# Hand-synchronised kernel for cross-attention-style FFN plus top-2 MoE, with five engine streams and split-precision float32r matmuls

A Trainium2 kernel in raw Bass, reviewed for correctness before it was run.

## The reference

~~~python
import numpy as np
import jax
import jax.numpy as jnp
def _softmax(x, axis=-1):
    return jax.nn.softmax(x, axis=axis)
def _gelu(x):
    return jax.nn.gelu(x, approximate=True)
def _silu(x):
    return jax.nn.silu(x)
def _sigmoid(x):
    return jax.nn.sigmoid(x)
def _layernorm(x, axis=-1, eps=1e-05):
    m = jnp.mean(x, axis=axis, keepdims=True)
    v = jnp.var(x, axis=axis, keepdims=True)
    return (x - m) / jnp.sqrt(v + eps)
def _scatter_add(tgt, idx, src, axis=0):
    return tgt.at[idx].add(src)
def _segment_sum(src, seg, n):
    return jax.ops.segment_sum(src, seg, n)
kernel_name = 'mk_xattn_ffn_d1_seqx_r8_ab7498'
def setup_inputs(seed: int=0):
    np.random.seed(seed)
    _w = jnp.asarray
    def _rec_inputs():
        import jax
        import jax.numpy as jnp
        _rk = jax.random.key(seed)
        x = -0.0003929 + 0.9999 * jax.random.normal(jax.random.fold_in(_rk, 1), (16, 128, 128), jnp.float32)
        _lenS = 128 - jax.random.randint(jax.random.fold_in(_rk, 7), (16,), 0, max(1, 128 // 4) + 1, jnp.int32)
        _lenS2 = 77 - jax.random.randint(jax.random.fold_in(_rk, 8), (16,), 0, max(1, 77 // 4) + 1, jnp.int32)
        _ctx_1024P = jax.random.normal(jax.random.fold_in(_rk, 11), (16, 16, 128), jnp.float32)
        _ctx_1024c = jax.random.dirichlet(jax.random.fold_in(_rk, 511), 0.3 * jnp.ones((16,), jnp.float32), (16, 77))
        _ctx_1024t = jnp.einsum('bsk,bkd->bsd', _ctx_1024c, _ctx_1024P)
        _ctx_1024t = _ctx_1024t * jax.lax.rsqrt(jnp.mean(jnp.square(_ctx_1024t)) + 1e-12) * 0.953939
        ctx_1024 = -3.05549e-07 + 0.0199987 * (_ctx_1024t + 0.3 * jax.random.normal(jax.random.fold_in(_rk, 611), (16, 77, 128), jnp.float32))
        return (x, ctx_1024)
    x, ctx_1024 = _rec_inputs()
    def _L0_xattn_setup():
        import jax, jax.numpy as jnp
        import numpy as np
        E, T, H, F = (8, 256, 128, 512)
        key = jax.random.key(seed)
        k1, k2, k3 = jax.random.split(key, 3)
        x = jax.random.normal(k1, (E, T, H), dtype=jnp.float32)
        w1 = jax.random.normal(k2, (E, F, H), dtype=jnp.float32) * 0.02
        w2 = jax.random.normal(k3, (E, F, H), dtype=jnp.float32) * 0.02
        return {'x': x, 'w1': w1, 'w2': w2}
    _L0_xattn_all = _L0_xattn_setup()
    _L0_xattn_in = {k: v for k, v in _L0_xattn_all.items() if k in ()}
    del _L0_xattn_all
    def _L0_ffn_setup():
        import jax, jax.numpy as jnp
        import numpy as np
        H = 128
        M = 64
        E = 16
        TOP_K = 2
        SCALE = 2.5
        NORM_TOPK = True
        B, S = (1, 128)
        def _moe(x, gate_w, w_gate, w_up, w_down, ws_gate, ws_up, ws_down):
            T = x.shape[0]
            shared = jax.nn.silu(x @ ws_gate) * (x @ ws_up) @ ws_down
            scores = jax.nn.sigmoid(x.astype(jnp.float32) @ gate_w.T.astype(jnp.float32))
            topk_w, topk_idx = jax.lax.top_k(scores, TOP_K)
            if NORM_TOPK and TOP_K > 1:
                topk_w = topk_w / (topk_w.sum(-1, keepdims=True) + 1e-20)
            topk_w = topk_w * SCALE
            route = jnp.zeros((T, E), topk_w.dtype).at[jnp.arange(T)[:, None], topk_idx].set(topk_w)
            g = jnp.einsum('th,ehm->etm', x, w_gate)
            u = jnp.einsum('th,ehm->etm', x, w_up)
            eo = jnp.einsum('etm,emh->eth', jax.nn.silu(g) * u, w_down)
            routed = jnp.einsum('te,eth->th', route.astype(x.dtype), eo)
            return routed + shared
        key = jax.random.key(seed)
        ks = jax.random.split(key, 8)
        std = 0.02
        return {'hidden_states': jax.random.normal(ks[0], (B, S, H), jnp.float32), 'gate_w': jax.random.normal(ks[1], (E, H), jnp.float32) * std, 'w_gate': jax.random.normal(ks[2], (E, H, M), jnp.float32) * std, 'w_up': jax.random.normal(ks[3], (E, H, M), jnp.float32) * std, 'w_down': jax.random.normal(ks[4], (E, M, H), jnp.float32) * std, 'ws_gate': jax.random.normal(ks[5], (H, M), jnp.float32) * std, 'ws_up': jax.random.normal(ks[6], (H, M), jnp.float32) * std, 'ws_down': jax.random.normal(ks[7], (M, H), jnp.float32) * std}
    _L0_ffn_all = _L0_ffn_setup()
    _L0_ffn_in = {k: v for k, v in _L0_ffn_all.items() if k in ('gate_w', 'w_gate', 'w_up', 'w_down', 'ws_gate', 'ws_up', 'ws_down')}
    del _L0_ffn_all
    return {'x': x, 'ctx_1024': ctx_1024, 'L0_ffn_gate_w': _L0_ffn_in['gate_w'], 'L0_ffn_w_gate': _L0_ffn_in['w_gate'], 'L0_ffn_w_up': _L0_ffn_in['w_up'], 'L0_ffn_w_down': _L0_ffn_in['w_down'], 'L0_ffn_ws_gate': _L0_ffn_in['ws_gate'], 'L0_ffn_ws_up': _L0_ffn_in['ws_up'], 'L0_ffn_ws_down': _L0_ffn_in['ws_down']}
def reference(x, ctx_1024, L0_ffn_gate_w, L0_ffn_w_gate, L0_ffn_w_up, L0_ffn_w_down, L0_ffn_ws_gate, L0_ffn_ws_up, L0_ffn_ws_down):
    import jax
    import jax.numpy as jnp
    def _L0_xattn_ref(x, w1, w2):
        import jax, jax.numpy as jnp
        import numpy as np
        E, T, H, F = (8, 256, 128, 512)
        h = jnp.einsum('eth,efh->etf', x, w1)
        a = jax.nn.gelu(h, approximate=True)
        return jnp.einsum('etf,efh->eth', a, w2)
    def _L0_ffn_ref(hidden_states, gate_w, w_gate, w_up, w_down, ws_gate, ws_up, ws_down):
        import jax, jax.numpy as jnp
        import numpy as np
        H = 128
        M = 64
        E = 16
        TOP_K = 2
        SCALE = 2.5
        NORM_TOPK = True
        B, S = (1, 128)
        def _moe(x, gate_w, w_gate, w_up, w_down, ws_gate, ws_up, ws_down):
            T = x.shape[0]
            shared = jax.nn.silu(x @ ws_gate) * (x @ ws_up) @ ws_down
            scores = jax.nn.sigmoid(x.astype(jnp.float32) @ gate_w.T.astype(jnp.float32))
            topk_w, topk_idx = jax.lax.top_k(scores, TOP_K)
            if NORM_TOPK and TOP_K > 1:
                topk_w = topk_w / (topk_w.sum(-1, keepdims=True) + 1e-20)
            topk_w = topk_w * SCALE
            route = jnp.zeros((T, E), topk_w.dtype).at[jnp.arange(T)[:, None], topk_idx].set(topk_w)
            g = jnp.einsum('th,ehm->etm', x, w_gate)
            u = jnp.einsum('th,ehm->etm', x, w_up)
            eo = jnp.einsum('etm,emh->eth', jax.nn.silu(g) * u, w_down)
            routed = jnp.einsum('te,eth->th', route.astype(x.dtype), eo)
            return routed + shared
        b, s, h = hidden_states.shape
        x = hidden_states.reshape(-1, h)
        out = _moe(x, gate_w, w_gate, w_up, w_down, ws_gate, ws_up, ws_down)
        return out.reshape(b, s, h)
    x = x + _L0_xattn_ref(_layernorm(x, axis=-1), ctx_1024, ctx_1024)
    x = x + _L0_ffn_ref(_layernorm(x, axis=-1), L0_ffn_gate_w, L0_ffn_w_gate, L0_ffn_w_up, L0_ffn_w_down, L0_ffn_ws_gate, L0_ffn_ws_up, L0_ffn_ws_down)
    return x
_drawn_inputs = setup_inputs
def setup_inputs(seed=0):
    import zlib
    import numpy as np
    out = dict(_drawn_inputs(seed))
    spreads = {}
    factors = {'L0_ffn_gate_w': 8.0,
     'L0_ffn_w_gate': 7.88,
     'L0_ffn_w_up': 7.844,
     'L0_ffn_w_down': 7.826,
     'L0_ffn_ws_gate': 8.0,
     'L0_ffn_ws_up': 8.0,
     'L0_ffn_ws_down': 8.0}
    for name, (base, spread) in spreads.items():
        noise = np.random.default_rng([zlib.crc32(name.encode()), seed]).standard_normal(out[name].shape)
        drawn = base * np.exp(spread * noise) if base else spread * noise
        out[name] = jnp.asarray(drawn.astype(out[name].dtype))
    for name, factor in factors.items():
        out[name] = (out[name] * factor).astype(out[name].dtype)
    return out
~~~

## The kernel

A first version; none has passed the check yet.

The kernel normalises x, runs a GELU block against the context as weights, adds the residual, normalises again, and applies a 16-expert top-2 MoE with a shared expert. The batch is handled as four groups of four sequences. Stage one of later groups overlaps the second layernorm and routing of group 0, and the MoE is then software-pipelined over nine slots per group in a loop. Expert matmuls use float32r high and low parts in three products. Routing weights reach the PE as three bf16 parts spread by a 0/1 matrix. All ordering uses explicit semaphores, with PSUM banks reused across phases.

~~~python
from contextlib import ExitStack
import concourse.bass as bass
from concourse import mybir
def xattn_moe_kernel(nc, x, ctx_kv, gate_w, w_gate, w_up, w_down, ws_gate, ws_up, ws_down, out):
    f32 = mybir.dt.float32
    f32r = mybir.dt.float32r
    bf16 = mybir.dt.bfloat16
    ALU = mybir.AluOpType
    ACT = mybir.ActivationFunctionType
    B, S, H = x.shape
    C = ctx_kv.shape[1]
    E, _, M = w_gate.shape
    GB = 4
    NG = B // GB
    T = GB * S
    PAIRS = E // 2
    SLOTS = PAIRS + 1
    ABUF = 4
    EPS = 1e-5
    TOPK_EPS = 1e-20
    ROUTE_SCALE = 2.5
    TOP = 2
    ABSENT = -3.0
    RPARTS = 3
    BN6, BN2 = 6, 2
    MAX8 = 8
    es = ExitStack()
    with es:
        def sb(name, shape, dt):
            return es.enter_context(nc.sbuf_tensor(name, shape, dt))
        def psum(name):
            return es.enter_context(nc.psum_tensor(name, [128, 512], f32))
        def sem(name):
            return es.enter_context(nc.semaphore(name))
        xs = sb("xs", [S, B, H], f32)
        cs = sb("cs", [C, B, H], f32)
        xn1 = sb("xn1", [S, B, H], f32)
        xn1T = sb("xn1T", [H, 2, GB, S], f32)
        csT = sb("csT", [H, 2, GB, C], f32)
        gel = sb("gel", [C, 2, GB, S], f32)
        xn2 = sb("xn2", [S, GB, H], f32)
        xn2T = sb("xn2T", [H, T], f32)
        xH = sb("xH", [H, B * S], f32r)
        xL = sb("xL", [H, B * S], f32r)
        wraw = sb("wraw", [H, 3, E * M], f32)
        wH = sb("wH", [H, 3, E * M], f32r)
        wL = sb("wL", [H, 3, E * M], f32r)
        shraw = sb("shraw", [H, 2 * M], f32)
        shH = sb("shH", [H, 2 * M], f32r)
        shL = sb("shL", [H, 2 * M], f32r)
        shd = sb("shd", [128, H], f32)
        gwr = sb("gwr", [E, H], f32)
        gwT = sb("gwT", [H, E], f32)
        silu_s = sb("silu_s", [128, 2, T], f32)
        gated = sb("gated", [128, 2, T], f32)
        act = sb("act", [128, ABUF, T], f32)
        actH = sb("actH", [128, ABUF, T], f32r)
        actL = sb("actL", [128, ABUF, T], f32r)
        sh_silu = sb("sh_silu", [128, T], f32)
        sh_act = sb("sh_act", [128, T], f32)
        yT = sb("yT", [H, T], f32)
        st1 = sb("st1", [S, B, BN6], f32)
        mv1 = sb("mv1", [S, B, BN2], f32)
        rs1 = sb("rs1", [S, B], f32)
        ve1 = sb("ve1", [S, B], f32)
        nb1 = sb("nb1", [S, B], f32)
        st2 = sb("st2", [S, GB, BN6], f32)
        mv2 = sb("mv2", [S, GB, BN2], f32)
        rs2 = sb("rs2", [S, GB], f32)
        ve2 = sb("ve2", [S, GB], f32)
        mhalf = sb("mhalf", [S, B], f32)
        SC = E + MAX8 - TOP
        score = sb("score", [S, GB, SC], f32)
        top8 = sb("top8", [S, GB, MAX8], f32)
        top2 = sb("top2", [S, GB, MAX8], f32)
        picked = sb("picked", [S, GB, SC], f32)
        rsum = sb("rsum", [S, GB], f32)
        rinv = sb("rinv", [S, GB], f32)
        r0 = sb("r0", [S, GB, E], f32)
        r1 = sb("r1", [S, GB, E], f32)
        r2 = sb("r2", [S, GB, E], f32)
        r3 = sb("r3", [S, GB, E], f32)
        rparts = sb("rparts", [S, GB, RPARTS * E], bf16)
        routeT = sb("routeT", [RPARTS * E, T], bf16)
        spread = sb("spread", [RPARTS * E, PAIRS, 2, M], bf16)
        identf = sb("identf", [128, 128], f32)
        identb = sb("identb", [128, 128], bf16)
        pG = [psum("pG0"), psum("pG1")]
        pU = [psum("pU0"), psum("pU1")]
        pR = psum("pR")
        pY = psum("pY")
        pA = psum("pA")
        pB = psum("pB")
        ld_x = [sem(f"ld_x{g}") for g in range(NG)]
        ld_c = [sem(f"ld_c{g}") for g in range(NG)]
        ld_gw = sem("ld_gw")
        ld_sh = sem("ld_sh")
        ld_shd = sem("ld_shd")
        ld_w = [sem(f"ld_w{i}") for i in range(3)]
        pool_seq = sem("pool_seq")
        dve_seq = sem("dve_seq")
        ident_ok = sem("ident_ok")
        spread_ok = sem("spread_ok")
        score_pad = sem("score_pad")
        mv1_ok = sem("mv1_ok")
        rs1_ok = sem("rs1_ok")
        xn1_ok = sem("xn1_ok")
        xn1_ps = sem("xn1_ps")
        ct_ps = sem("ct_ps")
        xn1T_ok = sem("xn1T_ok")
        csT_ok = sem("csT_ok")
        gw_ps = sem("gw_ps")
        gwT_ok = sem("gwT_ok")
        h_ps = sem("h_ps")
        gel_ok = sem("gel_ok")
        att_ps = sem("att_ps")
        x1_ok = sem("x1_ok")
        whi_ok = sem("whi_ok")
        wlo_ok = sem("wlo_ok")
        mv2_ok = sem("mv2_ok")
        rs2_ok = sem("rs2_ok")
        xn2_ok = sem("xn2_ok")
        xn2_ps = sem("xn2_ps")
        xn2T_ok = sem("xn2T_ok")
        xH_ok = sem("xH_ok")
        xL_ok = sem("xL_ok")
        lg_ps = sem("lg_ps")
        score_ok = sem("score_ok")
        rp_ok = sem("rp_ok")
        rt_ps = sem("rt_ps")
        rt_ok = sem("rt_ok")
        gate_ps = sem("gate_ps")
        up_ps = sem("up_ps")
        r_ps = sem("r_ps")
        silu_ok = sem("silu_ok")
        gated_ok = sem("gated_ok")
        act_ok = sem("act_ok")
        actH_ok = sem("actH_ok")
        actL_ok = sem("actL_ok")
        y_ps = sem("y_ps")
        yT_ok = sem("yT_ok")
        yt_ps = sem("yt_ps")
        y_ok = sem("y_ok")
        st_out = sem("st_out")
        xn1T_v = [xn1T[:, i] for i in range(2)]
        csT_v = [csT[:, i] for i in range(2)]
        gel_v = [gel[:, i] for i in range(2)]
        def bcast(ap2, n):
            return ap2.unsqueeze(2).to_broadcast([S, GB, n])
        block = es.enter_context(nc.Block())
        @block.sync
        def _(sp):
            for g in range(NG):
                b0 = g * GB
                sp.dma_start(xs[:, b0:b0 + GB, :], x[b0:b0 + GB].rearrange("b s h -> s b h")).then_inc(ld_x[g], 16)
                sp.dma_start(cs[:, b0:b0 + GB, :], ctx_kv[b0:b0 + GB].rearrange("b s h -> s b h")).then_inc(ld_c[g], 16)
                if g == 0:
                    sp.dma_start(gwr[:, :], gate_w).then_inc(ld_gw, 16)
                    sp.dma_start(shraw[:, 0:M], ws_gate).then_inc(ld_sh, 16)
                    sp.dma_start(shraw[:, M:2 * M], ws_up).then_inc(ld_sh, 16)
                    sp.dma_start(shd[M:2 * M, :], ws_down).then_inc(ld_shd, 16)
            def store(g):
                sp.wait_ge(y_ok, g + 1)
                sp.dma_start(out[bass.ds(g * GB, GB)].rearrange("b s h -> s b h"),
                             xs[:, bass.ds(g * GB, GB), :]).then_inc(st_out, 16)
            with sp.Fori(0, NG) as g:
                store(g)
            sp.wait_ge(st_out, 16 * NG)
        @block.gpsimd
        def _(pool):
            seq = [0]
            def chain(ins):
                seq[0] += 1
                ins.then_inc(pool_seq, 1)
                pool.wait_ge(pool_seq, seq[0])
            chain(pool.memset(identf[:, :], 0.0))
            pool.affine_select(out=identf[:, :], in_=identf[:, :], compare_op=ALU.not_equal, fill=1.0, base=0,
                               pattern=[[-1, 128]], channel_multiplier=1).then_inc(ident_ok, 1)
            pool.memset(mhalf[:, :], -0.5)
            def rstd(var, ve, rs, n, ready, at, done):
                pool.wait_ge(ready, at)
                chain(pool.tensor_scalar(ve, var, EPS, None, op0=ALU.add))
                pool.tensor_tensor(rs, ve, mhalf[:, 0:n], ALU.pow).then_inc(done, 1)
            rstd(mv1[:, 0:GB, 1], ve1[:, 0:GB], rs1[:, 0:GB], GB, mv1_ok, 1, rs1_ok)
            chain(pool.memset(identb[:, :], 0.0))
            pool.affine_select(out=identb[:, :], in_=identb[:, :], compare_op=ALU.not_equal, fill=1.0, base=0,
                               pattern=[[-1, 128]], channel_multiplier=1).then_inc(ident_ok, 1)
            pool.wait_ge(mv1_ok, 2)
            chain(pool.tensor_scalar(ve1[:, GB:B], mv1[:, GB:B, 1], EPS, None, op0=ALU.add))
            chain(pool.tensor_tensor(rs1[:, GB:B], ve1[:, GB:B], mhalf[:, GB:B], ALU.pow))
            chain(pool.tensor_tensor(nb1[:, GB:B], mv1[:, GB:B, 0], rs1[:, GB:B], ALU.mult))
            chain(pool.tensor_scalar(nb1[:, GB:B], nb1[:, GB:B], -1.0, None, op0=ALU.mult))
            for g in range(1, NG):
                for b in range(g * GB, (g + 1) * GB):
                    last = pool.tensor_scalar(xn1[:, b, :], xs[:, b, :], rs1[:, b:b + 1], nb1[:, b:b + 1],
                                              op0=ALU.mult, op1=ALU.add)
                last.then_inc(xn1_ok, 1)
            def w_lo(lo, raw, hi, n):
                pool.wait_ge(whi_ok, n)
                pool.tensor_tensor(lo, raw, hi.bitcast(f32), ALU.subtract).then_inc(wlo_ok, 1)
            w_lo(shL[:, :], shraw[:, :], shH[:, :], 1)
            w_lo(wL[:, 0], wraw[:, 0], wH[:, 0], 2)
            w_lo(wL[:, 1], wraw[:, 1], wH[:, 1], 3)
            def x_lo(g):
                pool.wait_ge(xH_ok, g + 1)
                pool.tensor_tensor(xL[:, bass.ds(g * T, T)], xn2T[:, :], xH[:, bass.ds(g * T, T)].bitcast(f32),
                                   ALU.subtract).then_inc(xL_ok, 1)
            def ln2_rstd(g):
                rstd(mv2[:, :, 1], ve2[:, :], rs2[:, :], GB, mv2_ok, g + 1, rs2_ok)
            def act_lo(g, k):
                i = (k - 1) % ABUF
                pool.wait_ge(actH_ok, g * PAIRS + k)
                pool.tensor_tensor(actL[:, i], act[:, i], actH[:, i].bitcast(f32), ALU.subtract).then_inc(actL_ok, 1)
            ln2_rstd(0)
            chain(pool.memset(spread[:, :, :, :], 0.0))
            for c in range(RPARTS):
                last = pool.affine_select(out=spread[:, :, :, :], in_=spread[:, :, :, :], compare_op=ALU.not_equal,
                                          fill=1.0, base=-c * E, pattern=[[-2, PAIRS], [-1, 2], [0, M]],
                                          channel_multiplier=1)
                if c < RPARTS - 1:
                    chain(last)
            last.then_inc(spread_ok, 1)
            x_lo(0)
            w_lo(wL[:, 2], wraw[:, 2], wH[:, 2], 4)
            act_lo(0, 1)
            def slots(g, nxt):
                for k in range(3, SLOTS):
                    act_lo(g, k - 1)
                    if nxt and k == 3:
                        pool_ln2(g + 1)
                    if nxt and k == 5:
                        x_lo(g + 1)
                act_lo(g, SLOTS - 1)
                if nxt:
                    act_lo(g + 1, 1)
            seq_at = seq[0]
            def pool_ln2(g):
                pool.wait_ge(mv2_ok, g + 1)
                pool.tensor_scalar(ve2[:, :], mv2[:, :, 1], EPS, None, op0=ALU.add).then_inc(pool_seq, 1)
                pool.wait_ge(pool_seq, g + seq_at)
                pool.tensor_tensor(rs2[:, :], ve2[:, :], mhalf[:, 0:GB], ALU.pow).then_inc(rs2_ok, 1)
            with pool.Fori(0, NG - 1) as g:
                slots(g, True)
            slots(NG - 1, False)
        @block.scalar
        def _(a):
            a.dma_start(wraw[:, 0].rearrange("h (e m) -> h e m", m=M), w_gate.rearrange("e h m -> h e m"))\
                .then_inc(ld_w[0], 16)
            a.dma_start(wraw[:, 1].rearrange("h (e m) -> h e m", m=M), w_up.rearrange("e h m -> h e m"))\
                .then_inc(ld_w[1], 16)
            a.dma_start(wraw[:, 2].rearrange("p (q h) -> p q h", h=H),
                        w_down.rearrange("(q e) m h -> (e m) q h", e=2)).then_inc(ld_w[2], 16)
            def evac(g):
                a.wait_ge(ct_ps, g + 1)
                a.copy(csT_v[g % 2], pU[g % 2][:, 0:GB * C].rearrange("h (b c) -> h b c", c=C)).then_inc(csT_ok, 1)
                a.wait_ge(xn1_ps, g + 1)
                a.copy(xn1T_v[g % 2], pG[g % 2][:, :].rearrange("h (b s) -> h b s", s=S)).then_inc(xn1T_ok, 1)
            def gelu(g):
                a.wait_ge(h_ps, g + 1)
                a.activation(gel_v[g % 2], pY[0:C, :].rearrange("c (b s) -> c b s", s=S),
                             ACT.Gelu_apprx_tanh).then_inc(gel_ok, 1)
            evac(0)
            gelu(0)
            for g in range(1, NG):
                evac(g)
                gelu(g)
                if g == 1:
                    a.wait_ge(gw_ps, 1)
                    a.copy(gwT[:, :], pB[:, 0:E]).then_inc(gwT_ok, 1)
                    a.wait_ge(ld_sh, 32)
                    a.copy(shH[:, :], shraw[:, :]).then_inc(whi_ok, 1)
                    for i in range(2):
                        a.wait_ge(ld_w[i], 16)
                        a.copy(wH[:, i], wraw[:, i]).then_inc(whi_ok, 1)
            def x_hi(g):
                a.wait_ge(xn2T_ok, g + 1)
                a.copy(xH[:, bass.ds(g * T, T)], xn2T[:, :]).then_inc(xH_ok, 1)
            def sigmoid(g):
                a.wait_ge(lg_ps, g + 1)
                a.activation(score[:, :, 0:E], pB[:, 0:GB * E].rearrange("s (b e) -> s b e", e=E),
                             ACT.Sigmoid).then_inc(score_ok, 1)
            def silu(g, k):
                a.wait_ge(gate_ps, g * SLOTS + k + 1)
                if k == 0:
                    a.activation(sh_silu[M:2 * M, :], pU[0][0:M, :], ACT.Silu).then_inc(silu_ok, 1)
                else:
                    i = (k - 1) % 2
                    a.activation(silu_s[:, i], pG[i][:, :], ACT.Silu).then_inc(silu_ok, 1)
            def act_hi(g, k):
                i = (k - 1) % ABUF
                a.wait_ge(act_ok, g * PAIRS + k)
                a.copy(actH[:, i], act[:, i]).then_inc(actH_ok, 1)
            def y_copy(g):
                a.wait_ge(y_ps, g + 1)
                a.copy(yT[:, :], pY[:, :]).then_inc(yT_ok, 1)
            x_hi(0)
            sigmoid(0)
            silu(0, 0)
            silu(0, 1)
            a.wait_ge(ld_w[2], 16)
            a.copy(wH[:, 2], wraw[:, 2]).then_inc(whi_ok, 1)
            act_hi(0, 1)
            silu(0, 2)
            def slots(g, nxt):
                for k in range(3, SLOTS):
                    act_hi(g, k - 1)
                    if nxt and k == 6:
                        sigmoid(g + 1)
                    silu(g, k)
                    if nxt and k == 5:
                        x_hi(g + 1)
                if nxt:
                    act_hi(g, SLOTS - 1)
                    silu(g + 1, 0)
                    silu(g + 1, 1)
                    y_copy(g)
                    act_hi(g + 1, 1)
                    silu(g + 1, 2)
                else:
                    act_hi(g, SLOTS - 1)
                    y_copy(g)
            with a.Fori(0, NG - 1) as g:
                slots(g, True)
            slots(NG - 1, False)
        @block.vector
        def _(v):
            seq = [0]
            def chain(ins, base=None):
                seq[0] += 1
                ins.then_inc(dve_seq, 1)
                v.wait_ge(dve_seq, seq[0] if base is None else base + seq[0])
            v.memset(score[:, :, E:SC], ABSENT)
            v.memset(top2[:, :, TOP:MAX8], ABSENT).then_inc(score_pad, 1)
            def ln_apply(dst, src, mv, rs):
                return v.tensor_scalar(dst, src, mv, rs, op0=ALU.subtract, op1=ALU.mult)
            def ln1_stats(b0, b1):
                for b in range(b0, b1):
                    if b % GB == 0:
                        v.wait_ge(ld_x[b // GB], 16)
                    last = v.bn_stats(st1[:, b, :], xs[:, b, :])
                chain(last)
                for b in range(b0, b1):
                    last = v.bn_aggr(mv1[:, b, :], st1[:, b, :])
                last.then_inc(mv1_ok, 1)
            ln1_stats(0, GB)
            v.wait_ge(rs1_ok, 1)
            v.wait_ge(mv1_ok, 1)
            for b in range(GB):
                last = ln_apply(xn1[:, b, :], xs[:, b, :], mv1[:, b, 0:1], rs1[:, b:b + 1])
            last.then_inc(xn1_ok, 1)
            ln1_stats(GB, B)
            def residual(g):
                v.wait_ge(att_ps, g + 1)
                sl = xs[:, g * GB:(g + 1) * GB, :]
                v.tensor_tensor(sl, pR[:, :].rearrange("s (b h) -> s b h", h=H), sl, ALU.add).then_inc(x1_ok, 1)
            def ln2_stats(g, ch):
                for b in range(GB):
                    last = v.bn_stats(st2[:, b, :], xs[:, bass.ds(g * GB + b, 1), :])
                ch(last)
                for b in range(GB):
                    last = v.bn_aggr(mv2[:, b, :], st2[:, b, :])
                last.then_inc(mv2_ok, 1)
            def ln2_apply(g):
                v.wait_ge(rs2_ok, g + 1)
                for b in range(GB):
                    last = ln_apply(xn2[:, b, :], xs[:, bass.ds(g * GB + b, 1), :], mv2[:, b, 0:1], rs2[:, b:b + 1])
                last.then_inc(xn2_ok, 1)
            def ln2_evac(g):
                v.wait_ge(xn2_ps, g + 1)
                v.tensor_copy(xn2T[:, :], pA[:, :]).then_inc(xn2T_ok, 1)
            def route_a(g, ch):
                v.wait_ge(score_ok, g + 1)
                for b in range(GB):
                    last = v.max(top8[:, b, :], score[:, b, 0:E])
                ch(last)
                ch(v.tensor_copy(top2[:, :, 0:TOP], top8[:, :, 0:TOP]))
                v.scalar_tensor_tensor(rsum[:, :], top8[:, :, 0], TOPK_EPS, top8[:, :, 1], op0=ALU.add, op1=ALU.add)
                for b in range(GB):
                    last = v.match_replace(picked[:, b, :], top2[:, b, :], score[:, b, :], ABSENT)
                ch(last)
                v.reciprocal(rinv[:, :], rsum[:, :])
                ch(v.tensor_scalar(r0[:, :, :], picked[:, :, 0:E], 0.0, ROUTE_SCALE, op0=ALU.is_lt, op1=ALU.mult))
            def route_b(g, ch):
                ch(v.tensor_tensor(r1[:, :, :], score[:, :, 0:E], r0[:, :, :], ALU.mult))
                ch(v.tensor_tensor(r2[:, :, :], r1[:, :, :], bcast(rinv[:, :], E), ALU.mult))
                ch(v.tensor_copy(rparts[:, :, 0:E], r2[:, :, :]))
                ch(v.tensor_tensor(r3[:, :, :], r2[:, :, :], rparts[:, :, 0:E], ALU.subtract))
                ch(v.tensor_copy(rparts[:, :, E:2 * E], r3[:, :, :]))
                v.tensor_tensor(rparts[:, :, 2 * E:3 * E], r3[:, :, :], rparts[:, :, E:2 * E],
                                ALU.subtract).then_inc(rp_ok, 1)
            def route_evac(g):
                v.wait_ge(rt_ps, g + 1)
                v.tensor_copy(routeT[:, :], pA[0:RPARTS * E, 0:T // 2].bitcast(bf16)).then_inc(rt_ok, 1)
            def gate_up(g, k):
                v.wait_ge(silu_ok, g * SLOTS + k + 1)
                if k == 0:
                    v.tensor_tensor(sh_act[M:2 * M, :], pU[0][M:2 * M, :], sh_silu[M:2 * M, :],
                                    ALU.mult).then_inc(gated_ok, 1)
                else:
                    i = (k - 1) % 2
                    v.wait_ge(up_ps, g * PAIRS + k)
                    v.tensor_tensor(gated[:, i], pU[i][:, :], silu_s[:, i], ALU.mult).then_inc(gated_ok, 1)
            def apply_route(g, k):
                i, j = (k - 1) % 2, (k - 1) % ABUF
                v.wait_ge(r_ps, g * PAIRS + k)
                v.wait_ge(gated_ok, g * SLOTS + k + 1)
                v.tensor_tensor(act[:, j], pR[:, :], gated[:, i], ALU.mult).then_inc(act_ok, 1)
            def out_add(g):
                v.wait_ge(yt_ps, g + 1)
                sl = xs[:, bass.ds(g * GB, GB), :]
                v.tensor_tensor(sl, pB[:, :].rearrange("s (b h) -> s b h", h=H), sl, ALU.add).then_inc(y_ok, 1)
            residual(0)
            v.wait_ge(x1_ok, 1)
            ln2_stats(0, chain)
            residual(1)
            ln2_apply(0)
            residual(2)
            residual(3)
            ln2_evac(0)
            v.wait_ge(score_pad, 1)
            route_a(0, chain)
            route_b(0, chain)
            gate_up(0, 0)
            route_evac(0)
            gate_up(0, 1)
            apply_route(0, 1)
            gate_up(0, 2)
            apply_route(0, 2)
            v.wait_ge(x1_ok, NG)
            before = seq[0]
            PER = 10
            def slots(g, nxt):
                seq[0] = before
                def ch(ins):
                    chain(ins, g * PER)
                for k in range(3, SLOTS):
                    if nxt and k == 3:
                        ln2_stats(g + 1, ch)
                    if nxt and k == 4:
                        ln2_apply(g + 1)
                    if nxt and k == 5:
                        ln2_evac(g + 1)
                    if nxt and k == 7:
                        route_a(g + 1, ch)
                    if nxt and k == 8:
                        route_b(g + 1, ch)
                        assert seq[0] == before + PER, seq[0] - before
                    gate_up(g, k)
                    apply_route(g, k)
                if nxt:
                    gate_up(g + 1, 0)
                    route_evac(g + 1)
                    gate_up(g + 1, 1)
                    apply_route(g + 1, 1)
                    gate_up(g + 1, 2)
                    apply_route(g + 1, 2)
                out_add(g)
            with v.Fori(0, NG - 1) as g:
                slots(g, True)
            slots(NG - 1, False)
        @block.tensor
        def _(pe):
            def transposes1(g):
                pe.wait_ge(ld_c[g], 16)
                if g >= 2:
                    pe.wait_ge(csT_ok, g - 1)
                    pe.wait_ge(xn1T_ok, g - 1)
                for b in range(GB):
                    last = pe.transpose(pU[g % 2][:, b * C:(b + 1) * C], cs[:, g * GB + b, :], identf[0:C, 0:C])
                last.then_inc(ct_ps, 1)
                pe.wait_ge(xn1_ok, g + 1)
                for b in range(GB):
                    last = pe.transpose(pG[g % 2][:, b * S:(b + 1) * S], xn1[:, g * GB + b, :], identf[:, :])
                last.then_inc(xn1_ps, 1)
            def attend(g):
                pe.wait_ge(csT_ok, g + 1)
                pe.wait_ge(xn1T_ok, g + 1)
                if g >= 1:
                    pe.wait_ge(gel_ok, g)
                for b in range(GB):
                    last = pe.matmul(pY[0:C, b * S:(b + 1) * S], csT_v[g % 2][:, b, :], xn1T_v[g % 2][:, b, :],
                                     start=True, stop=True)
                last.then_inc(h_ps, 1)
            def attend_out(g):
                pe.wait_ge(gel_ok, g + 1)
                if g >= 1:
                    pe.wait_ge(x1_ok, g)
                for b in range(GB):
                    last = pe.matmul(pR[:, b * H:(b + 1) * H], gel_v[g % 2][:, b, :], cs[:, g * GB + b, :],
                                     start=True, stop=True)
                last.then_inc(att_ps, 1)
            def ln2_transposes(g):
                pe.wait_ge(xn2_ok, g + 1)
                for b in range(GB):
                    last = pe.transpose(pA[:, b * S:(b + 1) * S], xn2[:, b, :], identf[:, :])
                last.then_inc(xn2_ps, 1)
            def logits(g):
                pe.wait_ge(xn2T_ok, g + 1)
                for b in range(GB):
                    last = pe.matmul(pB[:, b * E:(b + 1) * E], xn2T[:, b * S:(b + 1) * S], gwT[:, :],
                                     start=True, stop=True)
                last.then_inc(lg_ps, 1)
            def route_transposes(g):
                pe.wait_ge(rp_ok, g + 1)
                pAb = pA[0:RPARTS * E, 0:T // 2].bitcast(bf16)
                for b in range(GB):
                    last = pe.transpose(pAb[:, b * S:(b + 1) * S], rparts[:, b, :], identb[:, :])
                last.then_inc(rt_ps, 1)
            def three(dst, hi, lo, g):
                th, tl = xH[:, bass.ds(g * T, T)], xL[:, bass.ds(g * T, T)]
                pe.matmul(dst, hi, th, start=True, stop=False)
                pe.matmul(dst, hi, tl, start=False, stop=False)
                return pe.matmul(dst, lo, th, start=False, stop=True)
            def up_gate(g, k, waits=True):
                if k == 0:
                    if waits:
                        pe.wait_ge(gated_ok, g * SLOTS - 1)
                    pe.wait_ge(xL_ok, g + 1)
                    three(pU[0][:, :], shH[:, :], shL[:, :], g).then_inc(gate_ps, 1)
                    return
                q, i = k - 1, (k - 1) % 2
                c0 = q * 2 * M
                if k >= 2:
                    pe.wait_ge(gated_ok, g * SLOTS + k - 1)
                three(pG[i][:, :], wH[:, 0, c0:c0 + 2 * M], wL[:, 0, c0:c0 + 2 * M], g).then_inc(gate_ps, 1)
                if k == 1:
                    pe.wait_ge(gated_ok, g * SLOTS + 1)
                three(pU[i][:, :], wH[:, 1, c0:c0 + 2 * M], wL[:, 1, c0:c0 + 2 * M], g).then_inc(up_ps, 1)
            def spread_route(g, k, waits=True):
                if k == 1:
                    pe.wait_ge(rt_ok, g + 1)
                if waits:
                    pe.wait_ge(act_ok, g * PAIRS + k - 1)
                pe.matmul(pR[:, :], spread[:, k - 1].rearrange("e a m -> e (a m)"), routeT[:, :],
                          start=True, stop=True).then_inc(r_ps, 1)
            def down(g, k, waits=True):
                if k == 0:
                    pe.wait_ge(gated_ok, g * SLOTS + 1)
                    if waits:
                        pe.wait_ge(yT_ok, g)
                    pe.matmul(pY[:, :], shd[M:2 * M, :], sh_act[M:2 * M, :], start=True, stop=False)
                    return
                i, c0 = (k - 1) % ABUF, (k - 1) * H
                dH, dL = wH[:, 2, c0:c0 + H], wL[:, 2, c0:c0 + H]
                pe.wait_ge(actH_ok, g * PAIRS + k)
                pe.matmul(pY[:, :], dH, actH[:, i], start=False, stop=False)
                pe.matmul(pY[:, :], dL, actH[:, i], start=False, stop=False)
                pe.wait_ge(actL_ok, g * PAIRS + k)
                last = pe.matmul(pY[:, :], dH, actL[:, i], start=False, stop=(k == SLOTS - 1))
                if k == SLOTS - 1:
                    last.then_inc(y_ps, 1)
            def out_transposes(g):
                pe.wait_ge(yT_ok, g + 1)
                for b in range(GB):
                    last = pe.transpose(pB[:, b * H:(b + 1) * H], yT[:, b * S:(b + 1) * S], identf[:, :])
                last.then_inc(yt_ps, 1)
            pe.wait_ge(ident_ok, 1)
            transposes1(0)
            attend(0)
            transposes1(1)
            attend_out(0)
            pe.wait_ge(ld_gw, 16)
            pe.transpose(pB[:, 0:E], gwr[:, :], identf[0:E, 0:E]).then_inc(gw_ps, 1)
            attend(1)
            transposes1(2)
            attend_out(1)
            attend(2)
            transposes1(3)
            attend_out(2)
            ln2_transposes(0)
            attend(3)
            pe.wait_ge(gwT_ok, 1)
            logits(0)
            attend_out(3)
            pe.wait_ge(ident_ok, 2)
            pe.wait_ge(spread_ok, 1)
            pe.wait_ge(wlo_ok, 1)
            up_gate(0, 0, waits=False)
            route_transposes(0)
            pe.wait_ge(wlo_ok, 3)
            up_gate(0, 1)
            pe.wait_ge(x1_ok, NG)
            spread_route(0, 1, waits=False)
            up_gate(0, 2)
            spread_route(0, 2)
            pe.wait_ge(ld_shd, 16)
            down(0, 0, waits=False)
            pe.wait_ge(wlo_ok, 4)
            def slots(g, nxt):
                for k in range(3, SLOTS):
                    up_gate(g, k)
                    spread_route(g, k)
                    if nxt and k == 4:
                        ln2_transposes(g + 1)
                    if nxt and k == 5:
                        logits(g + 1)
                    if nxt and k == 8:
                        route_transposes(g + 1)
                    down(g, k - 2)
                if nxt:
                    up_gate(g + 1, 0)
                    down(g, SLOTS - 2)
                    up_gate(g + 1, 1)
                    spread_route(g + 1, 1)
                    down(g, SLOTS - 1)
                    up_gate(g + 1, 2)
                    spread_route(g + 1, 2)
                    out_transposes(g)
                    down(g + 1, 0)
                else:
                    down(g, SLOTS - 2)
                    down(g, SLOTS - 1)
                    out_transposes(g)
            with pe.Fori(0, NG - 1) as g:
                slots(g, True)
            slots(NG - 1, False)
_INS = ["x", "ctx_1024", "L0_ffn_gate_w", "L0_ffn_w_gate", "L0_ffn_w_up", "L0_ffn_w_down", "L0_ffn_ws_gate",
        "L0_ffn_ws_up", "L0_ffn_ws_down"]
_OUT = (16, 128, 128)
def kernel(**inputs):
    import numpy as np
    import concourse.bacc as bacc
    from concourse import mybir as mb
    from concourse.bass_utils import run_bass_kernel_spmd
    nc = bacc.Bacc("TRN2", target_bir_lowering=False, num_devices=1)
    arrays, args = {}, []
    for name in _INS:
        a = np.ascontiguousarray(inputs[name])
        arrays[f"in_{name}_dram"] = a
        args.append(nc.dram_tensor(f"in_{name}_dram", a.shape, mb.dt.from_np(a.dtype), kind="ExternalInput").ap())
    args.append(nc.dram_tensor("out_dram", _OUT, mb.dt.float32, kind="ExternalOutput").ap())
    xattn_moe_kernel(nc, *args)
    r = run_bass_kernel_spmd(nc, [arrays], core_ids=[0])
    return r.results[0]["out_dram"]
~~~

## The check

The check is the build for the chip, then a run in the instruction-level simulator with its race detector on. The run must end, and the outputs must be finite and agree with the reference within bounds. The ways it can end:

A. it passes
B. a data race: two accesses to the same memory (SBUF, PSUM or DRAM) that nothing orders, a PSUM bank conflict among them
C. a semaphore race: a wait that different increments can meet, or an increment or clear that is not ordered with a wait and can change what the wait sees
D. deadlock or hang: instructions wait on each other for ever, whether the build finds the cycle, the simulator stops, or the run times out
E. NaN or inf turns up in an output or on the way
F. wrong values: finite, but they differ from the reference by more than the check allows
G. a read of memory that was never written or still holds another tile's data, or an access out of bounds
H. the build refuses the kernel: no space, an operand or instruction that the hardware rules do not allow, or a check of the builder such as low-precision accumulation
I. the chip stops the program with an error

## The review, before the run

**Riskiest place: the straight-line prologue, where PE and VectorE interleave stage one of group 3 with stage two of group 0.**

PE issues `attend_out(2)`, `ln2_transposes(0)`, `attend(3)`, `pe.wait_ge(gwT_ok, 1)`, `logits(0)`, `attend_out(3)`. VectorE issues `residual(1)`, `ln2_apply(0)`, `residual(2)`, `residual(3)`, `ln2_evac(0)`.

- `logits(0)` starts with `pe.wait_ge(xn2T_ok, g + 1)`, so it needs `xn2T_ok` at 1. The only increment of `xn2T_ok` is in `ln2_evac`.
- On VectorE, `ln2_evac(0)` stands after `residual(3)`, which starts with `v.wait_ge(att_ps, g + 1)`, so it needs `att_ps` at 4.
- `att_ps` is raised once per `attend_out`. The fourth raise is `attend_out(3)`, which PE issues after `logits(0)`.

PE therefore waits for VectorE to pass `residual(3)`, while VectorE waits for PE to pass `logits(0)`. The Trainium skill's page "TensorE: Matmul & The Clock Gate" says that only LDWEIGHTS is pulled ahead and that matmuls run in program order. No reordering breaks the cycle.

**Is the cycle reached?** The earlier waits can all be met.
- `attend_out(2)` needs `gel_ok` 3 and `x1_ok` 2, which `residual(0)` and `residual(1)` supply.
- `ln2_apply(0)` needs `rs2_ok` 1. Pool gives it after `w_lo` 1 to 3, and ScalarE raises `whi_ok` to 3 in its `g == 1` step.
- `residual(2)` needs `att_ps` 3, which is available.
- `ln2_transposes(0)` needs `xn2_ok` 1, and `attend(3)` needs `csT_ok` 4 and `gel_ok` 3. All are available.
- PE then stops with `xn2T_ok` at 0, and VectorE stops with `att_ps` at 3. ScalarE finishes `gelu(3)` and stops in `x_hi(0)`. Pool stops in `x_lo(0)`. SP never sees `y_ok`.

Moving `ln2_evac(0)` ahead of `residual(3)`, or `attend_out(3)` ahead of `logits(0)`, would remove the cycle.

**Checked and found sound**
- `xn1_ok` is raised by VectorE once and then by Pool. Pool first waits `mv1_ok` 2, which VectorE raises after its own `xn1_ok`, so the increments are ordered.
- In stage one, pU and pG reuse is covered by `csT_ok`/`xn1T_ok` at `g - 1`, pR by `x1_ok`, and pY by `gel_ok`.
- `csT` and `gel` double buffers: the overwrite for group 2 waits on a PE increment that follows the group 0 read.
- pG and pU in the slots: `gated_ok >= g * SLOTS + k - 1` is exactly slot k-2. Slot 0 waits `g * SLOTS - 1`, which covers slot 7 of the previous group.
- pA alternates between ln2 and route transposes, covered by `rt_ok` and `xn2T_ok`. pB reuse follows from VectorE and ScalarE order.
- VectorE chain: 1 + 4 + 5 = 10 increments per trip, equal to `PER`; `before` is 12.
- Pool chain: `seq_at` is 11, and the first looped increment makes 12, which equals `g + seq_at` for argument 1.
- `match_replace`: six ABSENT values meet six padded columns, so only the two winners turn negative.
- Layouts: w_down merges `(e m)` evenly, shared gate and up land on partitions 0–63 and 64–127, and the spread matrix picks expert 2q + a.
- Space: eight PSUM banks are used, and the SBUF total is well below the limit.
- Numerics: the hi/lo products and the three bf16 routing parts keep close to fp32 accuracy.

**Smaller doubt:** `ln2_stats` and `ln2_apply` pair a `[S,1,H]` source from `bass.ds(g * GB + b, 1)` with two-dimensional outputs. A strict shape check in the builder could refuse that before any run.

Chances: A 2%, B 3%, C 2%, D 83%, E 1%, F 1%, G 1%, H 6%, I 1%.

Forecast: D

## The result

The version deadlocked.

~~~text
DeadlockException: Deadlock detected!
simulate(): machine quiescent with 35 timeline(s) still parked — deadlock:
  core 0 I-1252: parked on SemWait { wait: SyncWait { sync_type: semaphore, id: 157, ant_name: Some("y_ok"), wait_mode: sem_ge_reg, wait_value: None, wait_reg: Some("SP_tmp_69") }, receive_overhead_ns: 0 }
  core 0 I-1279: parked on DeviceAcquire { device: Engine { engine: Activation, component: WAIT_STAGE }, role: OTHER, parts: DeviceParts { mask: 65535, mode: 0 } }
  core 0 I-1280: parked on DeviceAcquire { device: Engine { engine: Activation, component: WAIT_STAGE }, role: OTHER, parts: DeviceParts { mask: 65535, mode: 0 } }
  core 0 I-150: parked on SemWait { wait: SyncWait { sync_type: semaphore, id: 139, ant_name: Some("xH_ok"), wait_mode: sem_ge_imm, wait_value: Some(1), wait_reg: None }, receive_overhead_ns: 35 }
  core 0 I-152: parked on DeviceAcquire { device: Engine { engine: Pool, component: WAIT_STAGE }, role: OTHER, parts: DeviceParts { mask: 65535, mode: 0 } }
  core 0 I-154: parked on DeviceAcquire { device: Engine { engine: Pool, component: WAIT_STAGE }, role: OTHER, parts: DeviceParts { mask: 65535, mode: 0 } }
  core 0 I-156: parked on DeviceAcquire { device: Engine { engine: Pool, component: WAIT_STAGE }, role: OTHER, parts: DeviceParts { mask: 65535, mode: 0 } }
  core 0 I-270: parked on SemWait { wait: SyncWait { sync_type: semaphore, id: 138, ant_name: Some("xn2T_ok"), wait_mode: sem_ge_imm, wait_value: Some(1), wait_reg: None }, receive_overhead_ns: 8 }
  core 0 I-272: parked on DeviceAcquire { device: Engine { engine: Activation, component: WAIT_STAGE }, role: OTHER, parts: DeviceParts { mask: 65535, mode: 0 } }
  core 0 I-274: parked on DeviceAcquire { device: Engine { engine: Activation, component: WAIT_STAGE }, role: OTHER, parts: DeviceParts { mask: 65535, mode: 0 } }
  core 0 I-276: parked on DeviceAcquire { device: Engine { engine: Activation, component: WAIT_STAGE }, role: OTHER, parts: DeviceParts { mask: 65535, mode: 0 } }
  core 0 I-278: parked on DeviceAcquire { device: Engine { engine: Activation, component: WAIT_STAGE }, role: OTHER, parts: DeviceParts { mask: 65535, mode: 0 } }
  core 0 I-280: parked on DeviceAcquire { device: Engine { engine: Activation, component: WAIT_STAGE }, role: OTHER, parts: DeviceParts { mask: 65535, mode: 0 } }
  core 0 I-282: parked on DeviceAcquire { device: Engine { engine: Activation, component: WAIT_STAGE }, role: OTHER, parts: DeviceParts { mask: 65535, mode: 0 } }
[cut]
~~~

## The repair

A later version passed the same check. Against the failing version:

~~~diff
--- before.py
+++ after.py
@@ -68,6 +68,7 @@
         mv2 = sb("mv2", [S, GB, BN2], f32)
         rs2 = sb("rs2", [S, GB], f32)
         ve2 = sb("ve2", [S, GB], f32)
+        epsc = sb("epsc", [S, GB], f32)
         mhalf = sb("mhalf", [S, B], f32)
         SC = E + MAX8 - TOP
         score = sb("score", [S, GB, SC], f32)
@@ -80,7 +81,7 @@
         r1 = sb("r1", [S, GB, E], f32)
         r2 = sb("r2", [S, GB, E], f32)
         r3 = sb("r3", [S, GB, E], f32)
-        rparts = sb("rparts", [S, GB, RPARTS * E], bf16)
+        rparts = sb("rparts", [S, GB, 128], bf16)
         routeT = sb("routeT", [RPARTS * E, T], bf16)
         spread = sb("spread", [RPARTS * E, PAIRS, 2, M], bf16)
         identf = sb("identf", [128, 128], f32)
@@ -176,7 +177,8 @@
             chain(pool.memset(identf[:, :], 0.0))
             pool.affine_select(out=identf[:, :], in_=identf[:, :], compare_op=ALU.not_equal, fill=1.0, base=0,
                                pattern=[[-1, 128]], channel_multiplier=1).then_inc(ident_ok, 1)
-            pool.memset(mhalf[:, :], -0.5)
+            pool.memset(epsc[:, :], EPS)
+            chain(pool.memset(mhalf[:, :], -0.5))
             def rstd(var, ve, rs, n, ready, at, done):
                 pool.wait_ge(ready, at)
                 chain(pool.tensor_scalar(ve, var, EPS, None, op0=ALU.add))
@@ -236,7 +238,7 @@
             seq_at = seq[0]
             def pool_ln2(g):
                 pool.wait_ge(mv2_ok, g + 1)
-                pool.tensor_scalar(ve2[:, :], mv2[:, :, 1], EPS, None, op0=ALU.add).then_inc(pool_seq, 1)
+                pool.tensor_tensor(ve2[:, :], mv2[:, :, 1], epsc[:, :], ALU.add).then_inc(pool_seq, 1)
                 pool.wait_ge(pool_seq, g + seq_at)
                 pool.tensor_tensor(rs2[:, :], ve2[:, :], mhalf[:, 0:GB], ALU.pow).then_inc(rs2_ok, 1)
             with pool.Fori(0, NG - 1) as g:
@@ -329,6 +331,7 @@
                 seq[0] += 1
                 ins.then_inc(dve_seq, 1)
                 v.wait_ge(dve_seq, seq[0] if base is None else base + seq[0])
+            v.memset(rparts[:, :, :], 0.0)
             v.memset(score[:, :, E:SC], ABSENT)
             v.memset(top2[:, :, TOP:MAX8], ABSENT).then_inc(score_pad, 1)
             def ln_apply(dst, src, mv, rs):
@@ -357,6 +360,7 @@
                 for b in range(GB):
                     last = v.bn_stats(st2[:, b, :], xs[:, bass.ds(g * GB + b, 1), :])
                 ch(last)
+            def ln2_aggregate():
                 for b in range(GB):
                     last = v.bn_aggr(mv2[:, b, :], st2[:, b, :])
                 last.then_inc(mv2_ok, 1)
@@ -369,7 +373,6 @@
                 v.wait_ge(xn2_ps, g + 1)
                 v.tensor_copy(xn2T[:, :], pA[:, :]).then_inc(xn2T_ok, 1)
             def route_a(g, ch):
-                v.wait_ge(score_ok, g + 1)
                 for b in range(GB):
                     last = v.max(top8[:, b, :], score[:, b, 0:E])
                 ch(last)
@@ -412,12 +415,14 @@
             residual(0)
             v.wait_ge(x1_ok, 1)
             ln2_stats(0, chain)
+            ln2_aggregate()
             residual(1)
             ln2_apply(0)
             residual(2)
+            ln2_evac(0)
             residual(3)
-            ln2_evac(0)
             v.wait_ge(score_pad, 1)
+            v.wait_ge(score_ok, 1)
             route_a(0, chain)
             route_b(0, chain)
             gate_up(0, 0)
@@ -445,7 +450,11 @@
                     if nxt and k == 8:
                         route_b(g + 1, ch)
                         assert seq[0] == before + PER, seq[0] - before
+                    if nxt and k == 6:
+                        v.wait_ge(score_ok, g + 2)
                     gate_up(g, k)
+                    if nxt and k == 3:
+                        ln2_aggregate()
                     apply_route(g, k)
                 if nxt:
                     gate_up(g + 1, 0)
@@ -502,7 +511,7 @@
                 last.then_inc(lg_ps, 1)
             def route_transposes(g):
                 pe.wait_ge(rp_ok, g + 1)
-                pAb = pA[0:RPARTS * E, 0:T // 2].bitcast(bf16)
+                pAb = pA[:, 0:T // 2].bitcast(bf16)
                 for b in range(GB):
                     last = pe.transpose(pAb[:, b * S:(b + 1) * S], rparts[:, b, :], identb[:, :])
                 last.then_inc(rt_ps, 1)
~~~

## Which parts matter

Each of these was run through the same check:

- only the part of the repair at lines 71 to 71 (from `mhalf = sb("mhalf", [S, B], f32)`) of the failing version: deadlocked, as before
- only the part of the repair at lines 360 to 372 (from `for b in range(GB):`) of the failing version: deadlocked, as before
- the repair without its part at lines 83 to 179 (from `rparts = sb("rparts", [S, GB, RPARTS * E], bf16)`) of the failing version: was refused by the build ("AssertionError: matmul output partition dimension mismatch: expected 48 (lhsT free dimension), but got 128 /   line 640, in kernel: xattn_moe_kernel(nc, *args) /   line 469, in xattn_moe_kernel: @block.tensor")
- the repair without its part at lines 239 to 332 (from `pool.tensor_scalar(ve2[:, :], mv2[:, :, 1], EPS, None, op0=ALU.add).th`) of the failing version: passed the check
- the repair without its part at lines 415 to 421 (from `residual(1)`) of the failing version: deadlocked, as before
- the repair without its part at lines 448 to 505 (from `gate_up(g, k)`) of the failing version: was refused by the build ("AssertionError: matmul output partition dimension mismatch: expected 128 (lhsT free dimension), but got 48 /   line 637, in kernel: xattn_moe_kernel(nc, *args) /   line 466, in xattn_moe_kernel: @block.tensor")

## Why

**The fault.** Two straight-line sequences that run before the slot loops order the same steps in opposite ways.

On the PE the order is `attend_out(2)`, `ln2_transposes(0)`, `attend(3)`, `pe.wait_ge(gwT_ok, 1)`, `logits(0)`, `attend_out(3)`. On VectorE it is `residual(1)`, `ln2_apply(0)`, `residual(2)`, `residual(3)`, `ln2_evac(0)`.

`logits(0)` begins with `pe.wait_ge(xn2T_ok, g + 1)`, so it needs 1. Only `ln2_evac` increments `xn2T_ok`, and on VectorE that call stands behind `residual(3)`. `residual(3)` begins with `v.wait_ge(att_ps, g + 1)`, so it needs 4. Each `attend_out` adds one, and the fourth stands behind `logits(0)` on the PE. So the PE waits for VectorE at `logits(0)`, and VectorE waits for the PE at `residual(3)`.

**How the message follows.** The printed lines show `y_ok` (the store), `xH_ok` at 1 (Pool's `x_lo(0)`) and `xn2T_ok` at 1. Two places wait for `xn2T_ok` at 1: `x_hi(0)` on ScalarE and `logits(0)` on the PE. The Activation entries parked after that line suggest `x_hi(0)`.

Either reading pins the place.
- ScalarE reaches `x_hi(0)` only after `gelu(3)`, hence after `attend(3)`. The PE at `logits(0)` has also issued `attend(3)`.
- In both cases `ln2_transposes(0)` and `attend_out(2)` were issued earlier.
- So VectorE has passed `ln2_apply(0)`, `att_ps` reaches 3 and `xn2_ps` is raised.
- `gwT_ok` came in ScalarE's `g == 1` step. On VectorE and the PE the waits left in this stretch are `att_ps` at 4 and `xn2T_ok` at 1.

The list is cut before any line that names `att_ps`, so VectorE's wait is deduced from code order.

**What cures it.** The repair puts `ln2_evac(0)` between `residual(2)` and `residual(3)`. Its own wait is `xn2_ps` at 1, and `residual(2)` ahead of it needs `att_ps` at 3; the PE gives both before `logits(0)`. `logits(0)` runs, then `attend_out(3)` (its `x1_ok` at 3 comes from `residual(2)`), and `att_ps` reaches 4. This removes the cycle; it does not hide it.

**What the part runs decide.** Without the part at lines 415 to 421 the kernel deadlocks again, so something in that part is needed. The run does not isolate the swap. Judging by its line range, that part also inserts the group 0 call `ln2_aggregate()`. With the split definition kept and that call gone, `mv2_ok` stays at 0 and `ln2_apply(0)` never gets `rs2_ok`. That is a second way to hang.

The `epsc` declaration alone, and the split of `ln2_stats` with the removed `score_ok` wait alone, both still deadlock.

The part at lines 239 to 332 is not needed: without it the repair passes. It holds Pool's change to `tensor_tensor` with `epsc` and the zeroing of `rparts`.

The two refusals, 48 against 128, show only that the width of `rparts` and the rows of `pAb` must change together. The failing version had 48 in both places and built.

**Not settled.** Whether the wider `rparts`, the chained `mhalf` memset, the earlier `score_ok` wait in the slots or the delayed aggregate were needed for anything was not isolated. The smallest repair of the deadlock that the evidence supports is moving `ln2_evac(0)` above `residual(3)` with nothing else changed; it was not run, so whether that kernel passes the whole check is not shown.

## On a chip

It would hang on a chip too: the order of the waits is in the code, and each engine follows its own instruction stream. The Trainium skill's page "Debugging Trainium Hangs" lists an unsatisfiable set of semaphore waits among the causes of a kernel hang; no chip run is shown.

## The review in hindsight

The review was right, and the letter follows from the cause it named. The deciding step was to list both prologues side by side and see that "The fourth raise is `attend_out(3)`, which PE issues after `logits(0)`", while `ln2_evac(0)` "stands after `residual(3)`".

It then checked that the cycle is reached, with `att_ps` at 3 and `xn2T_ok` at 0. It placed ScalarE in `x_hi(0)`, Pool in `x_lo(0)` and SP on `y_ok`, and the printed lines agree. The first reordering it offered is the one in the repair. The second, `attend_out(3)` ahead of `logits(0)`, was not run.

Its smaller doubt, that the builder might refuse the `[S,1,H]` sources in `ln2_stats` and `ln2_apply`, did not come true. The failing version reached the simulator with those lines, and the passing version keeps them.

## What to carry to other kernels

When a prologue interleaves two phases by hand, write each engine's call order in its own column and, for every wait, find the increment that meets it and what stands ahead of that increment on its own engine. Two engines that each put the other's needed step after their own wait hang, even when every count is right. When a part is taken out of a repair and the hang returns, check that the removal did not also drop a call that raises another semaphore, since the same verdict can then have a different cause.
